# A change to a kernel

A Trainium2 kernel in Tile for eight cores. Each change is traced through the code before it is run; then its result is given, and at the end why.

## The inputs

From the reference program:

~~~python
kernel_name = 'mk_seq_postln_d1_jaxref_r4_b59cee'
_drawn_inputs = setup_float32
def setup_float32(seed: int=0):
    np.random.seed(seed)
    _w = jnp.asarray
    def _L0_attn_setup():
        import jax, jax.numpy as jnp
        import numpy as np
        IN_FEATURES = 512
        HEAD_NUM = 64
        D = IN_FEATURES // HEAD_NUM
        SCALE = float(np.sqrt(D))
        key = jax.random.key(0)
        ks = jax.random.split(key, 9)
        F = IN_FEATURES
        x = jax.random.normal(ks[0], (4, 256, F), dtype=jnp.float32)
        w = lambda k: jax.random.normal(k, (F, F), dtype=jnp.float32) * 0.02
        b = lambda k: jax.random.normal(k, (F,), dtype=jnp.float32) * 0.01
        return {'x': x, 'Wq': w(ks[1]), 'bq': b(ks[2]), 'Wk': w(ks[3]), 'bk': b(ks[4]), 'Wv': w(ks[5]), 'bv': b(ks[6]), 'Wo': w(ks[7]), 'bo': b(ks[8])}
    _L0_attn_in = _L0_attn_setup()
    def _L0_ffn_setup():
        import jax, jax.numpy as jnp
        import numpy as np
        TOPK = 6
        CAP = 256
        ROUTE_SCALE = 1.0
        key = jax.random.key(0)
        k = jax.random.split(key, 6)
        B, T, C = (2, 512, 512)
        E, H, HS = (64, 64, 128)
        std = 0.01
        return {'x': jax.random.normal(k[0], (B, T, C), jnp.float32), 'w_gate': jax.random.normal(k[1], (C, E), jnp.float32) * std, 'w_shared_up': jax.random.normal(k[2], (C, 2 * HS), jnp.float32) * std, 'w_shared_down': jax.random.normal(k[3], (HS, C), jnp.float32) * std, 'w_up': jax.random.normal(k[4], (E, C, 2 * H), jnp.float32) * std, 'w_down': jax.random.normal(k[5], (E, H, C), jnp.float32) * std}
    _L0_ffn_in = _L0_ffn_setup()
    _d = {'L0_attn_x': _L0_attn_in['x'], 'L0_attn_Wq': _L0_attn_in['Wq'], 'L0_attn_bq': _L0_attn_in['bq'], 'L0_attn_Wk': _L0_attn_in['Wk'], 'L0_attn_bk': _L0_attn_in['bk'], 'L0_attn_Wv': _L0_attn_in['Wv'], 'L0_attn_bv': _L0_attn_in['bv'], 'L0_attn_Wo': _L0_attn_in['Wo'], 'L0_attn_bo': _L0_attn_in['bo'], 'L0_ffn_w_gate': _L0_ffn_in['w_gate'], 'L0_ffn_w_shared_up': _L0_ffn_in['w_shared_up'], 'L0_ffn_w_shared_down': _L0_ffn_in['w_shared_down'], 'L0_ffn_w_up': _L0_ffn_in['w_up'], 'L0_ffn_w_down': _L0_ffn_in['w_down']}
    _x0 = _d['L0_attn_x']
    _d['L0_attn_x'] = jax.random.normal(jax.random.fold_in(jax.random.key(0), 1), (1, 2048, 512), dtype=_x0.dtype)
    del _x0
    return _d
def setup_float32(seed=0):
    import zlib
    import numpy as np
    out = dict(_drawn_inputs(seed))
    spreads = {}
    factors = {'L0_attn_Wq': 8.0,
     'L0_attn_bq': 8.0,
     'L0_attn_Wk': 8.0,
     'L0_attn_bk': 8.0,
     'L0_attn_Wv': 7.693,
     'L0_attn_bv': 8.0,
     'L0_attn_Wo': 6.288,
     'L0_attn_bo': 5.907,
     'L0_ffn_w_gate': 8.0,
     'L0_ffn_w_shared_up': 8.0,
     'L0_ffn_w_shared_down': 8.0,
     'L0_ffn_w_up': 8.0,
     'L0_ffn_w_down': 8.0}
    for name, (base, spread) in spreads.items():
        noise = np.random.default_rng([zlib.crc32(name.encode()), seed]).standard_normal(out[name].shape)
        drawn = base * np.exp(spread * noise) if base else spread * noise
        out[name] = jnp.asarray(drawn.astype(out[name].dtype))
    for name, factor in factors.items():
        out[name] = (out[name] * factor).astype(out[name].dtype)
    return out
def setup_inputs():
    return {k: jnp.asarray(v).astype(jnp.bfloat16) for k, v in setup_float32(0).items()}
~~~

## The kernel

This version passes the check below. Parts that the changes do not touch are left out, as marked.

~~~python
import heapq
import numpy as np
import concourse.bass as bass
import concourse.tile as tile
from concourse import mybir
D = mybir.dt
ACT = mybir.ActivationFunctionType
ALU = mybir.AluOpType
AX = mybir.AxisListType
GROUPS = [list(range(8))]
PSUM = bass.MemoryType.PSUM
def input_shard_spec():
    c8 = ("core_a", "core_b", "hbm")
    return {
        "L0_attn_Wq": (None, c8),
        "L0_attn_Wk": (None, c8),
        "L0_attn_Wv": (None, c8),
        "L0_attn_bq": (c8,),
        "L0_attn_bk": (c8,),
        "L0_attn_bv": (c8,),
    }
class Task:
    def __init__(self, eng, dur, fn, deps, prio, acq, rel, lat):
        self.eng, self.dur, self.fn, self.prio = eng, dur, fn, prio
        self.deps = [d for d in deps if d is not None]
        self.acq, self.rel, self.lat = acq, rel, lat
        self.end = None
class Plan:
    SAME = {"DVE": 0.13, "ACT": 0.13, "PE": 0.0}
    def __init__(self, res):
        self.tasks = []
        self.res = {k: [0.0] * v for k, v in res.items()}
    def add(self, eng, dur, fn, deps=(), prio=0, acq=None, rel=(), lat=0.0):
        t = Task(eng, dur, fn, deps, prio, acq, rel, lat)
        self.tasks.append(t)
        return t
    def order(self):
        pending = list(self.tasks)
        free = {}
        out = []
        while pending:
            cand = {}
            for t in pending:
                if any(d.end is None for d in t.deps):
                    continue
                r = max([d.end + d.lat + (self.SAME.get(t.eng, 0.0) if d.eng == t.eng else 0.2) for d in t.deps], default=0.0)
                if t.acq is not None:
                    pool = self.res[t.acq]
                    if not pool:
                        continue
                    r = max(r, min(pool))
                cand.setdefault(t.eng, []).append((max(r, 0.0 if t.eng[0] == "*" else free.get(t.eng, 0.0)), t))
            best = None
            for eng, lst in cand.items():
                s0 = min(s for s, _ in lst)
                s, t = min(((s, t) for s, t in lst if s <= s0 + (0.25 if t.prio < 25 else 1e-9)), key=lambda p: p[1].prio)
                if best is None or s < best[0]:
                    best = (s, t)
            assert best is not None, "no runnable step"
            s, t = best
            if t.acq is not None:
                self.res[t.acq].remove(min(self.res[t.acq]))
            t.start, t.end = s, s + t.dur
            free[t.eng] = t.end
            for r in t.rel:
                self.res[r].append(t.end + 0.15)
            pending.remove(t)
            out.append(t)
        return out
def kernel(tc, ins, outs):
    nc = tc.nc
    x = ins["L0_attn_x"][0]
    out = outs[0][0]
    SC = float(1.0 / np.sqrt(8.0))
    ET = mybir.EngineType
    sel_np = np.zeros((64, 128), np.float32)
    for r in range(8):
        sel_np[r * 8 : r * 8 + r, :] = 1.0
    sel_dram = nc.inline_tensor(sel_np, name="sel_table")
    slot_np = np.tile(np.arange(32, dtype=np.float32)[None, :] - 200.0, (128, 1))
    slot_dram = nc.inline_tensor(slot_np, name="slot_table")
    from contextlib import ExitStack
    with ExitStack() as es:
        cp = es.enter_context(tc.tile_pool(name="const", bufs=1))
        ptp = es.enter_context(tc.tile_pool(name="ptp", bufs=7))
        sm = es.enter_context(tc.tile_pool(name="small", bufs=2))
        wk = es.enter_context(tc.tile_pool(name="work", bufs=1))
        psA = es.enter_context(tc.tile_pool(name="psA", bufs=2, space=PSUM))
        psB = es.enter_context(tc.tile_pool(name="psB", bufs=3, space=PSUM))
        psC = es.enter_context(tc.tile_pool(name="psC", bufs=1, space=PSUM))
        es.enter_context(tc.manual_schedule(engines={ET.PE, ET.Activation, ET.DVE}))
        def bank(dt=D.float32, shape=(128, 512)):
            return psB.tile(list(shape), dt, tag="bank", name="bank")
        def big():
            return psA.tile([128, 1024], D.float32, tag="big", name="big")
        def accb():
            return psC.tile([128, 512], D.float32, tag="acc", name="acc")
        P = Plan({"bank": 3, "big": 2, "acc": 1, "pt": 7, "or": 4, "xg": 4})
        xsrc = x.rearrange("(t p) f -> p t f", p=128)
        xn = []
        for c in range(8):
            t = wk.tile([128, 2, 512], D.bfloat16, tag="xn", bufs=8, name=f"xn{c}")
# ... lines 103 to 105 left out
        wqk = cp.tile([128, 4, 128], D.bfloat16, name="wqk")
        wv = cp.tile([128, 4, 64], D.bfloat16, name="wv")
        nc.scalar.dma_start(out=wqk[:, :, 64:128], in_=ins["L0_attn_Wq"].rearrange("(p k) n -> p k n", k=4))
        nc.scalar.dma_start(out=wqk[:, :, 0:64], in_=ins["L0_attn_Wk"].rearrange("(p k) n -> p k n", k=4))
        bqk_b = cp.tile([128, 1], D.bfloat16, name="bqk_b")
# ... lines 111 to 113 left out
        bv_c = cp.tile([128, 64], D.bfloat16, name="bv_c")
        nc.scalar.dma_start(out=bv_c[:], in_=ins["L0_attn_bv"].rearrange("(o n) -> o n", o=1).to_broadcast([128, 64]))
        bo_c = cp.tile([128, 512], D.bfloat16, name="bo_c")
        nc.scalar.dma_start(out=bo_c[:], in_=ins["L0_attn_bo"].rearrange("(o n) -> o n", o=1).to_broadcast([128, 512]))
        identb = cp.tile([128, 128], D.bfloat16, name="identb")
        nc.gpsimd.memset(identb[:], 1.0)
# ... lines 120 to 123 left out
        wsrc = cp.tile([128, 512], D.bfloat16, name="wsrc")
        nc.vector.memset(wsrc[:], 0.0)
        Q2 = wk.tile([128, 2048], D.float16, tag="Q2", name="Q2")
        K2 = wk.tile([128, 2048], D.float16, tag="K2", name="K2")
        KB = wk.tile([128, 2, 512], D.float16, tag="KB", name="KB")
        vaug = wk.tile([128, 16, 65], D.float16, name="vaug")
        nc.vector.memset(vaug[:, :, 64:65], 1.0)
        identf = cp.tile([128, 128], D.float32, name="identf")
        nc.gpsimd.tensor_copy(identf[:], identb[:])
        onesb = cp.tile([128, 128], D.bfloat16, name="onesb")
        nc.gpsimd.memset(onesb[:], 1.0)
        ltri = cp.tile([128, 128], D.bfloat16, name="ltri")
# ... lines 136 to 140 left out
        eps = cp.tile([128, 1], D.float32, name="eps")
        nc.gpsimd.memset(eps[:], 1e-5)
        zz = cp.tile([128, 64], D.float32, name="zz")
        nc.gpsimd.memset(zz[:], 0.0)
        magic = cp.tile([128, 1], D.float32, name="magic")
        nc.gpsimd.memset(magic[:], 1.5)
        bqk = cp.tile([128, 1], D.float32, name="bqk")
        bqs = cp.tile([128, 1], D.float32, name="bqs")
        G = {}
        T = {}
        def step(key, eng, dur, fn, deps=(), **kw):
            T[key] = P.add(eng, dur, fn, [T[d] for d in deps], **kw)
            return T[key]
        def pec(cols):
            return cols * 0.00051
        for c in range(8):
            step(("x", c), f"*x{c}", 3.0 + 0.8 * c, lambda: None)
        def bias_fn():
            nc.vector.tensor_copy(bqk[:], bqk_b[:])
            nc.vector.tensor_scalar_mul(bqs[:], bqk[:], SC)
# ... lines 161 to 164 left out
        KLP, VMP, VMB = 26, 20, "bank"
        EVS = {(0,0),(0,1),(1,0),(1,1),(2,0),(2,1),(3,0),(3,1)}
        def EVD(c, half):
            return (c, half) in EVS
        def tr_fn(c, half):
            if half == 0:
                xT[c] = wk.tile([128, 4, 512], D.bfloat16, tag="xT", bufs=4, name=f"xT{c}")
            pt = psA.tile([128, 2048], D.bfloat16, tag="big", name="big")
            for j in range(2):
                for kt in range(4):
                    nc.tensor.transpose(
                        pt[:, (j * 4 + kt) * 128 : (j * 4 + kt) * 128 + 128],
                        xn[2 * c + half][:, j, :].rearrange("p (a k) -> p k a", k=4)[:, kt, :],
                        identb[:],
                    )
            G["tr", c, half] = pt
        def ev_fn(c, half):
            dst = xT[c][:, :, half * 256 : half * 256 + 256].rearrange("p k (j a) -> p j k a", j=2)
            src = G["tr", c, half][:, 0:1024].rearrange("p (j k a) -> p j k a", j=2, k=4)
            if EVD(c, half):
                nc.vector.tensor_copy(dst, src)
            else:
                nc.scalar.copy(dst, src)
        def qk_fn(c):
            pq = G["qk", c] = bank()
            for kt in range(4):
                nc.tensor.matmul(pq[:], lhsT=wqk[:, kt, :], rhs=xT[c][:, kt, :], start=(kt == 0), stop=(kt == 3))
        def v_fn(c):
            pv = G["v", c] = bank() if VMB == "bank" else big()
            for j in range(4):
                for kt in range(4):
                    nc.tensor.matmul(
                        pv[:, j * 64 : j * 64 + 64],
                        lhsT=xT[c][:, kt, j * 128 : j * 128 + 128],
                        rhs=wv[:, kt, :],
                        start=(j == 0 and kt == 0),
                        stop=(j == 3 and kt == 3),
                        skip_group_check=True,
                    )
        def cs(c):
            return slice(512 * c, 512 * c + 512)
        def kev_fn(c):
            nc.scalar.activation(K2[0:64, cs(c)], G["qk", c][0:64, :], ACT.Identity, bias=bqk[0:64, :])
        def kb_fn(c):
            nc.gpsimd.tensor_copy(KB[64:128, c // 2, :], K2[0:64, cs(c)])
        def klo_fn(c):
            nc.vector.scalar_tensor_tensor(
                out=K2[64:128, cs(c)], in0=G["qk", c][0:64, :], scalar=bqk[0:64, :], in1=K2[0:64, cs(c)],
                op0=ALU.add, op1=ALU.subtract,
            )
        def one_fn(c):
            nc.gpsimd.memset(K2[96:97, cs(c)], 1.0)
        def qev_fn(c):
            nc.scalar.activation(Q2[64:128, cs(c)], G["qk", c][64:128, :], ACT.Identity, scale=SC, bias=bqs[64:128, :])
        def qd_fn(c):
            if c == 0:
                nc.vector.tensor_scalar(
                    out=Q2[0:64, cs(c)], in0=G["qk", c][64:128, :], scalar1=SC, scalar2=bqs[64:128, :],
                    op0=ALU.mult, op1=ALU.add,
                )
            else:
                nc.gpsimd.tensor_copy(Q2[0:64, cs(c)], Q2[64:128, cs(c)])
        def vev_fn(c):
            nc.scalar.copy(
                vaug[:, 4 * c : 4 * c + 4, 0:64], G["v", c][:, 0:256].rearrange("p (j f) -> p j f", j=4)
            )
        for c in range(4):
            for half in range(2):
                deps = [("x", 2 * c + half)]
                step(("tr", c, half), "PE", pec(1024), lambda c=c, h=half: tr_fn(c, h), deps, prio=10 + c, acq="big")
                on_dve = EVD(c, half)
                step(
                    ("ev", c, half), "DVE" if on_dve else "ACT", 0.6 if on_dve else 0.9,
                    lambda c=c, h=half: ev_fn(c, h), [("tr", c, half)], prio=10 + c, rel=["big"],
                )
            ev = [("ev", c, 0), ("ev", c, 1)]
# ... lines 241 to 243 left out
            if c == 0:
                step(("qd", c), "DVE", 0.6, lambda c=c: qd_fn(c), [("qev", c)], prio=10 + c)
            else:
                step(("qd", c), "POOL", 0.55, lambda c=c: qd_fn(c), [("qev", c)], prio=20 + c)
            step(
                ("klo", c), "DVE", 0.6, lambda c=c: klo_fn(c), [("kev", c), ("qd", c)], prio=KLP + c, rel=["bank"]
            )
            step(("one", c), "POOL", 0.3, lambda c=c: one_fn(c), [("klo", c)], prio=24 + c)
            if c % 2 == 1:
                step(("kb", c), "POOL", 0.55, lambda c=c: kb_fn(c), [("kev", c)], prio=19 + c)
        for c in range(4):
            ev = [("ev", c, 0), ("ev", c, 1)]
            step(("vm", c), "PE", 0.6, lambda c=c: v_fn(c), ev + ["wl", ("qk", 3)], prio=VMP + c, acq=VMB)
            step(("vev", c), "ACT", 0.3, lambda c=c: vev_fn(c), [("vm", c)], prio=VMP + c, rel=[VMB])
        def lw_fn():
            wo_b = wk.tile([128, 4, 512], D.bfloat16, tag="xT", bufs=4, name="wo_b")
            nc.sync.dma_start(out=wo_b[:], in_=ins["L0_attn_Wo"].rearrange("(k p) n -> p k n", p=128))
            wg_b = cp.tile([128, 4, 64], D.bfloat16, name="wg_b")
            nc.sync.dma_start(out=wg_b[:], in_=ins["L0_ffn_w_gate"].rearrange("(p k) n -> p k n", k=4))
            sel = cp.tile([8, 128], D.float32, name="sel")
            nc.sync.dma_start(out=sel[:], in_=sel_dram[bass.ds(pid * 8, 8), :])
            slotf = cp.tile([128, 32], D.float32, name="slotf")
            nc.sync.dma_start(out=slotf[:], in_=slot_dram[:, :])
            slotb = cp.tile([128, 32], D.bfloat16, name="slotb")
            nc.gpsimd.tensor_copy(slotb[:], slotf[:])
            G.update(slotb=slotb)
            xo = [cp.tile([128, 512], D.bfloat16, name=f"xo{h}") for h in range(2)]
            for h in range(2):
                nc.sync.dma_start(out=xo[h][:], in_=x[bass.ds(pid * 128 + h * 1024, 128), :])
            wsu = cp.tile([128, 4, 256], D.bfloat16, name="wsu")
            nc.sync.dma_start(out=wsu[:], in_=ins["L0_ffn_w_shared_up"].rearrange("(p k) n -> p k n", k=4))
            wsd = cp.tile([128, 512], D.bfloat16, name="wsd")
            nc.sync.dma_start(out=wsd[:], in_=ins["L0_ffn_w_shared_down"][:, :])
            wu, wd = [], []
            for g in range(8):
                t = cp.tile([128, 8, 4, 128], D.bfloat16, name=f"wu{g}")
# ... lines 280 to 283 left out
            for g in range(4):
                t = cp.tile([128, 8, 512], D.bfloat16, name=f"wd{g}")
# ... lines 286 to 290 left out
            wo = [wk.tile([128, 2, 512], D.float32r, tag="wo", bufs=2, name=f"wo{i}") for i in range(2)]
            for i in range(2):
                nc.gpsimd.tensor_copy(wo[i][:], wo_b[:, 2 * i : 2 * i + 2, :])
            wg = cp.tile([128, 4, 64], D.float32, name="wg")
            nc.gpsimd.tensor_copy(wg[:], wg_b[:])
            selb = cp.tile([8, 128], D.bfloat16, name="selb")
            nc.gpsimd.tensor_copy(selb[:], sel[:])
            xob = [cp.tile([128, 512], D.float32, name=f"xob{h}") for h in range(2)]
# ... lines 299 to 302 left out
        feats = [wk.tile([128, 8, 64], D.float32, tag="or", bufs=4, name=f"feats{h}") for h in range(2)]
        fr = [wk.tile([128, 8, 64], D.float32, tag="or", bufs=4, name=f"fr{h}") for h in range(2)]
        mx = cp.tile([128, 16, 2], D.float32, name="mx")
        P1E = 0
        CH = [(0, 2), (2, 3), (5, 3), (8, 3), (11, 3), (14, 2)]
        def p1_mm(j, u):
            ps = G["p1", j, u] = big()
            nc.tensor.matmul(
                ps[:, 0:512], lhsT=Q2[0:64, j * 128 : j * 128 + 128], rhs=K2[0:64, 1024 * u : 1024 * u + 512],
                start=True, stop=True,
            )
            nc.tensor.matmul(
                ps[:, 512:1024], lhsT=Q2[64:128, j * 128 : j * 128 + 128], rhs=KB[64:128, u, :],
                start=True, stop=True,
            )
        def p1_red(j, u):
            nc.vector.tensor_reduce(out=mx[:, j, u : u + 1], in_=G["p1", j, u][:], axis=AX.X, op=ALU.max)
# ... lines 320 to 326 left out
        def mr_red(c):
            j0, n = CH[c]
            G["m4", c] = sm.tile([128, 4], D.bfloat16, tag="m4", name="m4")
            nc.vector.tensor_reduce(out=G["m4", c][:, 0:n], in_=mx[:, j0 : j0 + n, :], axis=AX.X, op=ALU.max)
        def mr_tr(c):
            pm = G["pm", c] = bank(D.bfloat16, (128, 1024))
            for j in range(CH[c][1]):
                nc.tensor.transpose(pm[0:1, j * 128 : j * 128 + 128], G["m4", c][:, j : j + 1], identb[:])
        def mr_ev(c):
            j0, n = CH[c]
            nc.scalar.mul(Q2[96:97, j0 * 128 : (j0 + n) * 128], G["pm", c][0:1, 0 : n * 128], -1.0)
        def s_fn(c, tt):
            j0, n = CH[c]
            ps = G["s", c, tt] = bank()
            nc.tensor.matmul(
                ps[:, 0 : n * 128], lhsT=K2[:, tt * 128 : tt * 128 + 128],
                rhs=Q2[:, j0 * 128 : (j0 + n) * 128], start=True, stop=True,
            )
        def e_fn(c, tt):
            n = CH[c][1]
            pt = G["pt", c, tt] = ptp.tile([128, 384], D.float16, tag="pt", name="pt")
            nc.scalar.activation(pt[:, 0 : n * 128], G["s", c, tt][:, 0 : n * 128], ACT.Exp)
# ... lines 349 to 361 left out
        def n_fn(c):
            j0, n = CH[c]
            accv = G["acc", c][:, 0 : n * 65].rearrange("p (j f) -> p j f", j=n)
            rc = sm.tile([128, 4, 1], D.float32, tag="rc", name="rc")
            nc.vector.reciprocal(rc[:, 0:n], accv[:, :, 64:65])
            nc.vector.tensor_tensor(
                out=feats[c // 3][:, j0 % 8 : j0 % 8 + n, :],
                in0=accv[:, :, 0:64],
                in1=rc[:, 0:n].to_broadcast([128, n, 64]),
                op=ALU.mult,
            )
        def nb_fn(c):
            j0, n = CH[c]
            f = feats[c // 3][:, j0 % 8 : j0 % 8 + n, :]
            nc.gpsimd.tensor_tensor(out=f, in0=f, in1=bv_c[:].unsqueeze(1).to_broadcast([128, n, 64]), op=ALU.add)
# ... lines 377 to 400 left out
        def a2a_fn(h):
            with tc.collective(replica_groups=GROUPS, shared_outs=[fr[h][:]], sems=1) as cc:
                (r,) = cc.sems
                inc = cc.remote_dma_broadcast_einops(fr[h][:], feats[h][:], remote_sem=r, rearrange="R p S f -> S p R f")
                cc.wait_inc(r, inc, acquire=[fr[h][:]])
        for h in range(2):
            step(("a2a", h), "*cc", 3.0 + (2.0 if h == 0 else 0.5), lambda h=h: a2a_fn(h), [("nb", 3 * h + i) for i in range(3)])
        x1 = [cp.tile([128, 512], D.float32, name=f"x1_{h}") for h in range(2)]
        x1T = [cp.tile([128, 4, 128], D.bfloat16, name=f"x1T{h}") for h in range(2)]
        def pbank(h):
            return big() if h == 0 else bank()
        def pa_tr(h):
            pf = G["pf", h] = pbank(h)
            fv = fr[h][:].rearrange("p r f -> p (r f)")
            for kt in range(4):
                nc.tensor.transpose(pf[:, kt * 128 : kt * 128 + 128], fv[:, kt * 128 : kt * 128 + 128], identf[:])
        def pa_ev(h):
            G["fT", h] = sm.tile([128, 4, 128], D.float32r, tag="fx", bufs=1, name="fT")
            nc.scalar.copy(G["fT", h][:], G["pf", h][:, 0:512].rearrange("p (k a) -> p k a", k=4))
        def pa_wo(h):
            pw = G["pw", h] = pbank(h)
            for kt in range(4):
                nc.tensor.matmul(pw[:, 0:512], lhsT=G["fT", h][:, kt, :], rhs=G["wo"][kt // 2][:, kt % 2, :], start=(kt == 0), stop=(kt == 3))
        def pa_add(h):
            G["y", h] = sm.tile([128, 512], D.float32, tag="y", bufs=1, name="y")
            nc.vector.tensor_tensor(out=G["y", h][:], in0=G["pw", h][:, 0:512], in1=G["xo"][h][:], op=ALU.add)
        def ln_stats(key, src):
            st = sm.tile([128, 6], D.float32, tag="lnst", name="st")
            nc.vector.bn_stats(out=st[:], in_=src())
            G["mv", key] = sm.tile([128, 2], D.float32, tag="lnmv", name="mv")
            nc.vector.bn_aggr(out=G["mv", key][:], in_=st[:])
        def ln_newton(key):
            rs = G["rs", key] = sm.tile([128, 1], D.float32, tag="lnrs", name="rs")
            ve = G["ve", key] = sm.tile([128, 1], D.float32, tag="lnve", name="ve")
            nc.vector.tensor_scalar_add(ve[:], G["mv", key][:, 1:2], 1e-5)
            ri = rs[:].bitcast(D.int32)
            nc.vector.tensor_scalar(out=ri, in0=ve[:].bitcast(D.int32), scalar1=1, scalar2=None, op0=ALU.logical_shift_right)
            nc.vector.tensor_scalar(out=ri, in0=ri, scalar1=-1.0, scalar2=float(0x5F3759DF), op0=ALU.mult, op1=ALU.add)
        def ln_newton2(key):
            rs, ve = G["rs", key], G["ve", key]
            w = sm.tile([128, 1], D.float32, tag="lnw", name="w")
            for _ in range(3):
                nc.gpsimd.tensor_tensor(out=w[:], in0=rs[:], in1=rs[:], op=ALU.mult)
                nc.gpsimd.tensor_tensor(out=w[:], in0=w[:], in1=ve[:], op=ALU.mult)
                nc.gpsimd.tensor_scalar(out=w[:], in0=w[:], scalar1=-0.5, scalar2=1.5, op0=ALU.mult, op1=ALU.add)
                nc.gpsimd.tensor_tensor(out=rs[:], in0=rs[:], in1=w[:], op=ALU.mult)
        def ln_sqrt(key):
            G["sd", key] = sm.tile([128, 1], D.float32, tag="lnsd", name="sd")
            nc.scalar.activation(G["sd", key][:], G["mv", key][:, 1:2], ACT.Sqrt, bias=eps[:])
        def ln_recip(key):
            G["rs", key] = sm.tile([128, 1], D.float32, tag="lnrs", name="rs")
            nc.vector.reciprocal(G["rs", key][:], G["sd", key][:])
        def ln_norm(key, dst, src):
            nc.vector.tensor_scalar(
                out=dst, in0=src, scalar1=G["mv", key][:, 0:1], scalar2=G["rs", key][:],
                op0=ALU.subtract, op1=ALU.mult,
            )
        def pb_tr(h):
            px = G["px", h] = pbank(h)
            for kt in range(4):
                nc.tensor.transpose(
                    px[:, kt * 128 : kt * 128 + 128],
                    x1[h][:].rearrange("p (a k) -> p k a", k=4)[:, kt, :],
                    identf[:],
                )
        def pb_ev1(h):
            nc.scalar.copy(x1T[h][:], G["px", h][:, 0:512].rearrange("p (k a) -> p k a", k=4))
        def pb_ev2(h):
            G["xf", h] = sm.tile([128, 4, 128], D.float32, tag="fx", bufs=1, name="xf")
            nc.vector.tensor_copy(G["xf", h][:], G["px", h][:, 0:512].rearrange("p (k a) -> p k a", k=4))
        def pg_mm(h):
            pg = G["pg", h] = pbank(h)
            for kt in range(4):
                nc.tensor.matmul(
                    pg[:, 0:64], lhsT=G["xf", h][:, kt, :], rhs=G["wg"][:, kt, :], start=(kt == 0), stop=(kt == 3)
                )
        msk = [cp.tile([128, 64], D.bfloat16, name=f"msk{h}") for h in range(2)]
        wgt = [cp.tile([128, 64], D.float32, name=f"wgt{h}") for h in range(2)]
        cnt = [cp.tile([1, 64], D.bfloat16, name=f"cnt{h}") for h in range(2)]
        cntr = [cp.tile([8, 64], D.bfloat16, name=f"cntr{h}") for h in range(2)]
        def g_tanh(h):
            G["gs", h] = sm.tile([128, 64], D.float32, tag="gs", name="gs")
            nc.scalar.activation(G["gs", h][:], G["pg", h][:, 0:64], ACT.Tanh, scale=0.5)
        def g_top(h):
            s = G["gs", h]
            nc.vector.tensor_scalar(out=s[:], in0=s[:], scalar1=0.5, scalar2=0.5, op0=ALU.mult, op1=ALU.add)
            t8 = sm.tile([128, 8], D.float32, tag="t8", name="t8")
            nc.vector.max(out=t8[:], in_=s[:])
            gt = sm.tile([128, 64], D.float32, tag="ggt", name="ggt")
            ngt = sm.tile([128, 1], D.float32, tag="gngt", name="gngt")
            nc.vector.tensor_scalar(out=gt[:], in0=s[:], scalar1=t8[:, 5:6], scalar2=None, op0=ALU.is_gt)
            eq = sm.tile([128, 64], D.float32, tag="geq", name="geq")
            nc.vector.tensor_scalar(out=eq[:], in0=s[:], scalar1=t8[:, 5:6], scalar2=None, op0=ALU.is_equal)
            nc.vector.tensor_reduce(out=ngt[:], in_=gt[:], axis=AX.X, op=ALU.add)
            pre = sm.tile([128, 64], D.float32, tag="gpre", name="gpre")
# ... lines 496 to 503 left out
        def g_wgt(h):
            s = G["gs", h]
            ws = sm.tile([128, 1], D.float32, tag="gws", name="gws")
            nc.vector.tensor_tensor(out=s[:], in0=s[:], in1=msk[h][:], op=ALU.mult)
            nc.vector.tensor_reduce(out=ws[:], in_=s[:], axis=AX.X, op=ALU.add)
            nc.vector.reciprocal(ws[:], ws[:])
            nc.vector.tensor_scalar_mul(wgt[h][:], s[:], ws[:])
        def c_mm(h):
            G["pc", h] = pbank(h)
            nc.tensor.matmul(G["pc", h][0:1, 0:64], lhsT=onesb[:, 0:1], rhs=msk[h][:], start=True, stop=True)
        def c_ev(h):
            nc.scalar.copy(cnt[h][:], G["pc", h][0:1, 0:64])
        def c_ag(h):
            with tc.collective(replica_groups=GROUPS, shared_outs=[cntr[h][:]], sems=1) as cc:
                (r,) = cc.sems
                inc = cc.remote_dma_broadcast_einops(cntr[h][:], cnt[h][:], remote_sem=r, repeat="R p e -> S (R p) e")
                cc.wait_inc(r, inc, acquire=[cntr[h][:]])
        def g2_mm(h):
            pp = G["pp", h] = pbank(h)
            nc.tensor.matmul(pp[:, 0:64], lhsT=ltri[:], rhs=msk[h][:], start=True, stop=False)
            if h == 1:
                nc.tensor.matmul(pp[:, 0:64], lhsT=onesb[0:8, :], rhs=cntr[0][:], start=False, stop=False)
            nc.tensor.matmul(pp[:, 0:64], lhsT=G["selb"][:], rhs=cntr[h][:], start=False, stop=True)
        def grouped(t):
            return t[:].rearrange("p (Q b i) -> p Q i b", Q=8, b=2)
        def natural(t):
            return t.rearrange("p (Q i b) -> p Q i b", Q=8, b=2)
        wf = [cp.tile([128, 64], D.float32, name=f"wf{h}") for h in range(2)]
        wfg = [cp.tile([128, 64], D.bfloat16, name=f"wfg{h}") for h in range(2)]
        def g2_wf(h):
            nc.vector.scalar_tensor_tensor(
                out=wf[h][:], in0=G["pp", h][:, 0:64], scalar=256.0, in1=wgt[h][:], op0=ALU.is_lt, op1=ALU.mult
            )
            nc.vector.tensor_copy(grouped(wfg[h]), natural(wf[h][:]))
        loc = [cp.tile([128, 64], D.float32, name=f"loc{h}") for h in range(2)]
        locg = [cp.tile([128, 64], D.bfloat16, name=f"locg{h}") for h in range(2)]
        flag = [cp.tile([1, 1], D.int32, name=f"flag{h}") for h in range(2)]
        def gl_mm(h):
            G["pl", h] = pbank(h)
            nc.tensor.matmul(G["pl", h][:, 0:64], lhsT=ltri[:], rhs=msk[h][:], start=True, stop=True)
        def gl_m(h):
            nc.vector.scalar_tensor_tensor(
                out=loc[h][:], in0=G["pl", h][:, 0:64], scalar=-200.0, in1=msk[h][:], op0=ALU.add, op1=ALU.mult
            )
            nc.vector.tensor_copy(grouped(locg[h]), natural(loc[h][:]))
        def flag_fn(h):
            fm = sm.tile([1, 1], D.float32, tag="fm", name="fm")
            nc.vector.tensor_reduce(out=fm[:], in_=cnt[h][:], axis=AX.X, op=ALU.max)
            nc.vector.tensor_copy(flag[h][:], fm[:])
        for h in range(2):
            p0 = 20 if h == 0 else 22
            PB = "big" if h == 0 else "bank"
            step(("pa_tr", h), "PE", 0.84, lambda h=h: pa_tr(h), [("a2a", h)] + [("p1r", 12, 1)] * (h == 0), prio=p0, acq=PB)
            step(("pa_ev", h), "ACT", 0.48, lambda h=h: pa_ev(h), [("pa_tr", h)], prio=p0, rel=[PB])
            step(("pa_wo", h), "PE", pec(2048), lambda h=h: pa_wo(h), [("pa_ev", h), "lw"], prio=p0, acq=PB)
            step(("pa_add", h), "DVE", 0.6, lambda h=h: pa_add(h), [("pa_wo", h)], prio=p0, rel=[PB])
            step(("l1s", h), "DVE", 0.75, lambda h=h: ln_stats(("a", h), lambda: G["y", h][:]), [("pa_add", h)], prio=p0)
            if h == 0:
                step(("l1q", h), "DVE", 0.5, lambda h=h: ln_newton(("a", h)), [("l1s", h)], prio=p0)
                step(("l1r", h), "POOL", 2.0, lambda h=h: ln_newton2(("a", h)), [("l1q", h)], prio=p0)
            else:
                step(("l1q", h), "ACT", 2.8, lambda h=h: ln_sqrt(("a", h)), [("l1s", h)], prio=p0)
                step(("l1r", h), "DVE", 0.2, lambda h=h: ln_recip(("a", h)), [("l1q", h)], prio=p0)
            step(("l1n", h), "DVE", 0.6, lambda h=h: ln_norm(("a", h), x1[h][:], G["y", h][:]), [("l1r", h)], prio=p0)
            step(("pb_tr", h), "PE", 0.84, lambda h=h: pb_tr(h), [("l1n", h)], prio=p0, acq=PB)
            step(("pb_e1", h), "ACT", 0.48, lambda h=h: pb_ev1(h), [("pb_tr", h)], prio=p0)
            step(("pb_e2", h), "DVE", 0.6, lambda h=h: pb_ev2(h), [("pb_e1", h)], prio=p0, rel=[PB])
            step(("pg", h), "PE", 0.5, lambda h=h: pg_mm(h), [("pb_e2", h), "lw"], prio=p0, acq=PB)
            step(("gtanh", h), "ACT", 0.15, lambda h=h: g_tanh(h), [("pg", h)], prio=p0, rel=[PB])
            step(("gtop", h), "DVE", 1.8, lambda h=h: g_top(h), [("gtanh", h)], prio=p0)
            step(("gwgt", h), "DVE", 0.8, lambda h=h: g_wgt(h), [("gtop", h)], prio=p0)
            step(("cmm", h), "PE", 0.05, lambda h=h: c_mm(h), [("gtop", h)], prio=p0, acq=PB)
            step(("cev", h), "ACT", 0.1, lambda h=h: c_ev(h), [("cmm", h)], prio=p0, rel=[PB])
            step(("cag", h), "*cc", 3.0, lambda h=h: c_ag(h), [("cev", h)])
            step(
                ("g2mm", h), "PE", 0.15, lambda h=h: g2_mm(h), [("cag", h), ("cag", 0)], prio=p0, acq=PB
            )
            step(("g2wf", h), "DVE", 0.2, lambda h=h: g2_wf(h), [("g2mm", h), ("gwgt", h)], prio=p0, rel=[PB])
            step(("glmm", h), "PE", 0.05, lambda h=h: gl_mm(h), [("gtop", h)], prio=p0, acq=PB)
            step(("glm", h), "DVE", 0.4, lambda h=h: gl_m(h), [("glmm", h)], prio=p0, rel=[PB])
            step(("flag", h), "DVE", 0.35, lambda h=h: flag_fn(h), [("cev", h)], prio=p0)
        Hs = [cp.tile([128, 128], D.bfloat16, name=f"Hs{h}") for h in range(2)]
        x1b = [cp.tile([128, 512], D.bfloat16, name=f"x1b{h}") for h in range(2)]
        hT = [cp.tile([128, 8, 128], D.bfloat16, name=f"hT{h}") for h in range(2)]
        oh, ohw, xg, oT = {}, {}, {}, {}
        def x1b_fn(h):
            nc.gpsimd.tensor_copy(x1b[h][:], x1[h][:])
        def oh_fn(h, q):
            if q % 2 == 0:
                oh[h, q // 2] = wk.tile([128, 32, 32], D.bfloat16, tag="xn", bufs=8, name=f"oh{h}{q}")
            nc.vector.tensor_tensor(
                out=oh[h, q // 2][:, 16 * (q % 2) : 16 * (q % 2) + 16, :],
                in0=locg[h][:, 16 * q : 16 * q + 16].unsqueeze(2).to_broadcast([128, 16, 32]),
                in1=G["slotb"][:].unsqueeze(1).to_broadcast([128, 16, 32]), op=ALU.is_equal,
            )
        def ohw_fn(h, k):
            ohw[h, k] = wk.tile([128, 32, 32], D.bfloat16, tag="xn", bufs=8, name=f"ohw{h}{k}")
            nc.gpsimd.tensor_tensor(
                out=ohw[h, k][:], in0=oh[h, k][:],
                in1=wfg[h][:, 32 * k : 32 * k + 32].unsqueeze(2).to_broadcast([128, 32, 32]), op=ALU.mult,
            )
        def ga_fn(h, q, k2):
            if k2 == 0:
                xg[h, q] = wk.tile([128, 4, 512], D.bfloat16, tag="xT", bufs=4, name=f"xg{h}{q}")
            ps = G["ga", h, q, k2] = big()
            for i in range(2):
                nc.tensor.matmul(
                    ps[:, 512 * i : 512 * i + 512],
                    lhsT=x1b[h][:].rearrange("p (a k) -> p k a", k=4)[:, 2 * k2 + i, :],
                    rhs=oh[h, q // 2][:, 16 * (q % 2) : 16 * (q % 2) + 16, :].rearrange("p e s -> p (e s)"),
                    start=True, stop=True,
                )
        def ge_fn(h, q, k2):
            dst = xg[h, q][:, 2 * k2 : 2 * k2 + 2, :].rearrange("p k s -> p (k s)")
            (nc.scalar.copy if k2 == 0 else nc.vector.tensor_copy)(dst, G["ga", h, q, k2][:])
        def um_fn(h, q):
            ps = G["u", h, q] = bank()
            for g in range(4):
                Q, b = 2 * q + g // 2, g % 2
                for kt in range(4):
                    for i in range(4):
                        e = 8 * Q + 2 * i + b
                        o = (4 * g + i) * 32
                        nc.tensor.matmul(
                            ps[32 * i : 32 * i + 32, 128 * g : 128 * g + 128], lhsT=xg[h, q][:, kt, o : o + 32],
                            rhs=G["wu"][e // 8][:, e % 8, kt, :],
                            start=(g == 0 and kt == 0), stop=(g == 3 and kt == 3), skip_group_check=True,
                        )
        def ua_fn(h, q):
            sg = G["sg", h, q] = sm.tile([128, 4, 64], D.bfloat16, tag="sg", bufs=3, name="sg")
            nc.scalar.activation(sg[:], G["u", h, q][:].rearrange("p (g n) -> p g n", g=4)[:, :, 0:64], ACT.Silu)
        def ux_fn(h, q):
            hq = G["hq", h, q] = sm.tile([128, 4, 64], D.bfloat16, tag="hq", bufs=2, name="hq")
            nc.vector.tensor_tensor(
                out=hq[:], in0=G["u", h, q][:].rearrange("p (g n) -> p g n", g=4)[:, :, 64:128], in1=G["sg", h, q][:],
                op=ALU.mult,
            )
        def ht_fn(h, q):
            pt = G["ht", h, q] = bank(D.bfloat16, (128, 1024))
            for k in range(2):
                nc.tensor.transpose(
                    pt[:, 128 * k : 128 * k + 128],
                    G["hq", h, q][:, 2 * k : 2 * k + 2, :].rearrange("p g n -> p (g n)"), identb[:],
                )
        def he_fn(h, q):
            nc.vector.tensor_copy(
                hT[h][:, 2 * q : 2 * q + 2, :].rearrange("p k s -> p (k s)"), G["ht", h, q][:, 0:256]
            )
        def dm_fn(h, Q):
            ps = G["d", h, Q] = big()
            for b in range(2):
                for i in range(4):
                    nc.tensor.matmul(
                        ps[32 * i : 32 * i + 32, 512 * b : 512 * b + 512],
                        lhsT=hT[h][64 * b : 64 * b + 64, Q, 32 * i : 32 * i + 32],
                        rhs=G["wd"][Q // 2][64 * b : 64 * b + 64, 4 * (Q % 2) + i, :],
                        start=True, stop=True, skip_group_check=True,
                    )
        def de_fn(h, Q):
            o = G["or", h, Q] = wk.tile([128, 1024], D.bfloat16, tag="or", bufs=4, name="orr")
            (nc.scalar.copy if DEA(Q) else nc.vector.tensor_copy)(o[:], G["d", h, Q][:])
        def DEA(Q):
            return Q % 4 != 3
        def ot_fn(h, k):
            pt = G["ot", h, k] = bank(D.bfloat16, (128, 1024))
            w = ohw[h, k][:].rearrange("p e s -> p (e s)")
            for g in range(8):
                nc.tensor.transpose(pt[:, 128 * g : 128 * g + 128], w[:, 128 * g : 128 * g + 128], identb[:])
        def oe_fn(h, k):
            if k == 0:
                oT[h] = wk.tile([128, 16, 128], D.bfloat16, tag=("Q2", "K2")[h], name=f"oT{h}")
            nc.vector.tensor_copy(
                oT[h][:, 8 * k : 8 * k + 8, :].rearrange("p g t -> p (g t)"), G["ot", h, k][:]
            )
        def cm_fn(h, Q):
            if Q == 0:
                G["po", h] = accb()
                nc.tensor.matmul(G["po", h][:], lhsT=Hs[h][:], rhs=G["wsd"][:], start=True, stop=False)
            for b in range(2):
                nc.tensor.matmul(
                    G["po", h][:], lhsT=oT[h][:, 2 * Q + b, :], rhs=G["or", h, Q][:, 512 * b : 512 * b + 512],
                    start=False, stop=(Q == 7 and b == 1),
                )
        def us_mm(h):
            ps = G["us", h] = bank()
            for which in range(2):
                for kt in range(4):
                    nc.tensor.matmul(
                        ps[:, which * 128 : which * 128 + 128], lhsT=G["wsu"][:, kt, which * 128 : which * 128 + 128],
                        rhs=x1T[h][:, kt, :],
                        start=(which == 0 and kt == 0), stop=(which == 1 and kt == 3), skip_group_check=True,
                    )
        def us_act(h):
            sg = G["sgs", h] = sm.tile([128, 4, 64], D.bfloat16, tag="sg", bufs=3, name="sg")
            nc.scalar.activation(sg[:, 0:2, :].rearrange("p a b -> p (a b)"), G["us", h][:, 128:256], ACT.Silu)
        def us_mul(h):
            nc.vector.tensor_tensor(
                out=Hs[h][:], in0=G["us", h][:, 0:128], in1=G["sgs", h][:, 0:2, :].rearrange("p a b -> p (a b)"),
                op=ALU.mult,
            )
        ovw = cp.tile([128, 64], D.float32, name="ovw")
        ovs = cp.tile([128, 128], D.bfloat16, name="ovs")
        ovh = cp.tile([128, 128], D.bfloat16, name="ovh")
        def over_fn(h):
            rv = nc.values_load(
                flag[h][:], engines={ET.PE, ET.Activation, ET.DVE}, min_val=0, max_val=128,
                skip_runtime_bounds_check_because="a count of 128 tokens' selections of one expert",
            )
            with tc.If(rv > 32):
                nc.vector.scalar_tensor_tensor(
                    out=ovw[:], in0=loc[h][:], scalar=-168.0, in1=wf[h][:], op0=ALU.is_ge, op1=ALU.mult
                )
                nc.vector.tensor_tensor(out=ovw[:], in0=ovw[:], in1=msk[h][:], op=ALU.mult)
                ps = accb()
                for e in range(64):
                    b = e % 2
                    for kt in range(4):
                        nc.tensor.matmul(
                            ps[:, 0:128], lhsT=G["wu"][e // 8][:, e % 8, kt, :], rhs=x1T[h][:, kt, :],
                            start=(kt == 0), stop=(kt == 3),
                        )
                    nc.scalar.activation(ovs[64:128, :], ps[0:64, 0:128], ACT.Silu)
                    nc.vector.tensor_tensor(
                        out=ovh[64 * b : 64 * b + 64, :], in0=ps[64:128, 0:128], in1=ovs[64:128, :], op=ALU.mult
                    )
                    nc.tensor.matmul(
                        ps[:], lhsT=ovh[64 * b : 64 * b + 64, :],
                        rhs=G["wd"][e // 16][64 * b : 64 * b + 64, (e % 16) // 2, :], start=True, stop=True,
                    )
                    nc.vector.scalar_tensor_tensor(
                        out=x1[h][:], in0=ps[:], scalar=ovw[:, e : e + 1], in1=x1[h][:], op0=ALU.mult, op1=ALU.add
                    )
        def l2_add(h):
            G["y2", h] = sm.tile([128, 512], D.float32, tag="y", bufs=1, name="y")
            nc.vector.tensor_tensor(out=G["y2", h][:], in0=G["po", h][:], in1=x1[h][:], op=ALU.add)
        def l2_norm(h, q):
            og = G["og", h, q] = cp.tile([128, 256], D.bfloat16, name=f"og{h}{q}")
            ln_norm(("b", h), og[:], G["y2", h][:, 256 * q : 256 * q + 256])
        def fin(h, q):
            tag = "wo" if h == 0 else ("Q2", "K2")[q]
            o = wk.tile([128, 8, 256], D.bfloat16, tag=tag, bufs=2 if h == 0 else 1, name=f"oall{h}{q}")
            with tc.collective(replica_groups=GROUPS, shared_outs=[o[:]], sems=1) as cc:
                (r,) = cc.sems
                inc = cc.remote_dma_broadcast_einops(o[:], G["og", h, q][:], remote_sem=r, repeat="R p f -> S p R f")
                cc.wait_inc(r, inc, acquire=[o[:]])
            dst = out[h * 1024 : (h + 1) * 1024, 256 * q : 256 * q + 256].rearrange("(r p) f -> p r f", p=128)
            for i in range(2):
                nc.sync.dma_start(out=dst[:, 4 * i : 4 * i + 4], in_=o[:, 4 * i : 4 * i + 4])
        last_e = ("e", 5, 15)
        for h in range(2):
            p0 = 200 + 100 * h
            step(("x1b", h), "POOL", 0.65, lambda h=h: x1b_fn(h), [("l1n", h)], prio=20)
            step(("usm", h), "PE", pec(1024), lambda h=h: us_mm(h), [("pb_e1", h), ("e", 5, 10)], prio=p0 + 40, acq="bank")
            step(("usa", h), "ACT", 0.2, lambda h=h: us_act(h), [("usm", h), last_e], prio=p0 + 40)
            step(("usx", h), "DVE", 0.2, lambda h=h: us_mul(h), [("usa", h)], prio=p0 + 40, rel=["bank"])
            for q in range(4):
                step(("oh", h, q), "DVE", 0.6, lambda h=h, q=q: oh_fn(h, q), [("glm", h), "lw", ("tr", 3, 1)], prio=p0)
                for k2 in range(2):
                    step(
                        ("ga", h, q, k2), "PE", pec(1024), lambda h=h, q=q, k2=k2: ga_fn(h, q, k2),
                        [("oh", h, q), ("x1b", h), "lw"],
                        prio=p0 + 1 + q, acq="big",
                    )
                    step(
                        ("ge", h, q, k2), "ACT" if k2 == 0 else "DVE", 0.92 if k2 == 0 else 1.13,
                        lambda h=h, q=q, k2=k2: ge_fn(h, q, k2), [("ga", h, q, k2)] + ([("um", 0, q)] if h else []),
                        prio=p0 + 1 + q, rel=["big"],
                    )
                step(
                    ("um", h, q), "PE", 1.15, lambda h=h, q=q: um_fn(h, q), [("ge", h, q, 0), ("ge", h, q, 1)],
                    prio=p0 + 1 + q, acq="bank",
                )
                step(("ua", h, q), "ACT", 0.28, lambda h=h, q=q: ua_fn(h, q), [("um", h, q), last_e], prio=p0 + 1 + q)
                step(("ux", h, q), "DVE", 0.35, lambda h=h, q=q: ux_fn(h, q), [("ua", h, q)], prio=p0 + 1 + q, rel=["bank"])
                step(("ht", h, q), "PE", 0.14, lambda h=h, q=q: ht_fn(h, q), [("ux", h, q)], prio=p0 + 1 + q, acq="bank")
                step(("he", h, q), "DVE", 0.22, lambda h=h, q=q: he_fn(h, q), [("ht", h, q)], prio=p0 + 1 + q, rel=["bank"])
            for k in range(2):
                step(
                    ("ohw", h, k), "POOL", 1.1, lambda h=h, k=k: ohw_fn(h, k),
                    [("g2wf", h), ("oh", h, 2 * k), ("oh", h, 2 * k + 1)], prio=p0,
                )
                step(
                    ("ot", h, k), "PE", 0.55, lambda h=h, k=k: ot_fn(h, k), [("ohw", h, k)], prio=p0 + 20, acq="bank"
                )
                step(
                    ("oe", h, k), "DVE", 0.62, lambda h=h, k=k: oe_fn(h, k), [("ot", h, k), ("s", 5, 15)],
                    prio=p0 + 20, rel=["bank"],
                )
            step(
                ("over", h), "*ov", 0.0, lambda h=h: over_fn(h),
                [("flag", h), ("g2wf", h), last_e] + ([("l2a", 0)] if h else []), lat=0.5,
            )
            for Q in range(8):
                step(("dm", h, Q), "PE", 0.35, lambda h=h, Q=Q: dm_fn(h, Q), [("he", h, Q // 2)], prio=p0 + 10 + Q, acq="big")
                step(
                    ("de", h, Q), "ACT" if DEA(Q) else "DVE", 0.92 if DEA(Q) else 1.13, lambda h=h, Q=Q: de_fn(h, Q),
                    [("dm", h, Q)], prio=p0 + 10 + Q, acq="or", rel=["big"],
                )
                step(
                    ("cm", h, Q), "PE", pec(1024) + (0.27 if Q == 0 else 0.0), lambda h=h, Q=Q: cm_fn(h, Q),
                    [("de", h, Q), ("oe", h, Q // 4)] + ([("cm", h, Q - 1)] if Q else [("usx", h), ("over", h)]),
                    prio=p0 + 30 + Q, acq="acc" if Q == 0 else None, rel=["or"],
                )
            step(("l2a", h), "DVE", 0.6, lambda h=h: l2_add(h), [("cm", h, 7)], prio=7, rel=["acc"])
            step(("l2s", h), "DVE", 0.75, lambda h=h: ln_stats(("b", h), lambda: G["y2", h][:]), [("l2a", h)], prio=7)
            step(("l2q", h), "ACT", 2.8, lambda h=h: ln_sqrt(("b", h)), [("l2s", h)], prio=7)
            step(("l2r", h), "DVE", 0.2, lambda h=h: ln_recip(("b", h)), [("l2q", h)], prio=7)
            for q in range(2):
                step(("l2n", h, q), "DVE", 0.35, lambda h=h, q=q: l2_norm(h, q), [("l2r", h)], prio=7)
                step(("fin", h, q), "*cc", 7.0, lambda h=h, q=q: fin(h, q), [("l2n", h, q), ("s", 5, 15)])
        wps = accb()
        for _ in range(8):
            nc.tensor.matmul(wps[:], lhsT=wsrc[:, 0:128], rhs=wsrc[:], start=True, stop=True)
        seq = P.order()
        pe_end = 0.0
        for t in seq:
            if t.eng == "PE":
                gap = t.start - pe_end
                if pe_end > 0.0 and t.start < T["av", 0, 0].start and gap > 0.35:
                    for _ in range(int((gap - 0.08) / 0.27)):
                        nc.tensor.matmul(wps[:], lhsT=wsrc[:, 0:128], rhs=wsrc[:], start=True, stop=True)
                pe_end = t.end
            t.fn()
~~~

## The check

Each version is built for the chip and then run in the instruction-level simulator with its race detector on. The run must end, and the outputs must be finite and agree with the reference within bounds. A version can fail by a data race, a semaphore race, a deadlock, NaN or inf, wrong values, a read of memory that it has not written, or a refusal by the build. The simulator fills memory that was never written with NaN and refuses most reads of bytes that still belong to an earlier tile. Tile gives a tile its slot at its first write; tiles of one tag take their slots in the order in which the code first writes them, while other ready work may be reordered; a deadlock over slots is found when the kernel is built.

## Change 1, to the kernel above

~~~diff
--- before.py
+++ after.py
@@ -7,6 +7,7 @@
 ACT = mybir.ActivationFunctionType
 ALU = mybir.AluOpType
 AX = mybir.AxisListType
+SLOTS = 32
 GROUPS = [list(range(8))]
 PSUM = bass.MemoryType.PSUM
 def input_shard_spec():
@@ -78,6 +79,7 @@
         sel_np[r * 8 : r * 8 + r, :] = 1.0
     sel_dram = nc.inline_tensor(sel_np, name="sel_table")
     slot_np = np.tile(np.arange(32, dtype=np.float32)[None, :] - 200.0, (128, 1))
+    slot_np[:, SLOTS:] = 999.0
     slot_dram = nc.inline_tensor(slot_np, name="slot_table")
     from contextlib import ExitStack
     with ExitStack() as es:
@@ -702,37 +704,47 @@
                 op=ALU.mult,
             )
         ovw = cp.tile([128, 64], D.float32, name="ovw")
-        ovs = cp.tile([128, 128], D.bfloat16, name="ovs")
-        ovh = cp.tile([128, 128], D.bfloat16, name="ovh")
         def over_fn(h):
             rv = nc.values_load(
                 flag[h][:], engines={ET.PE, ET.Activation, ET.DVE}, min_val=0, max_val=128,
                 skip_runtime_bounds_check_because="a count of 128 tokens' selections of one expert",
             )
-            with tc.If(rv > 32):
+            with tc.If(rv > SLOTS):
                 nc.vector.scalar_tensor_tensor(
-                    out=ovw[:], in0=loc[h][:], scalar=-168.0, in1=wf[h][:], op0=ALU.is_ge, op1=ALU.mult
+                    out=ovw[:], in0=loc[h][:], scalar=SLOTS - 200.0, in1=wf[h][:], op0=ALU.is_ge, op1=ALU.mult
                 )
                 nc.vector.tensor_tensor(out=ovw[:], in0=ovw[:], in1=msk[h][:], op=ALU.mult)
-                ps = accb()
-                for e in range(64):
-                    b = e % 2
+                ps = big()
+                acc = accb()
+                for g in range(16):
                     for kt in range(4):
                         nc.tensor.matmul(
-                            ps[:, 0:128], lhsT=G["wu"][e // 8][:, e % 8, kt, :], rhs=x1T[h][:, kt, :],
+                            ps[:, 0:512].rearrange("p (e n) -> p e n", e=4), lhsT=x1T[h][:, kt, :],
+                            rhs=G["wu"][g // 2][:, 4 * (g % 2) : 4 * (g % 2) + 4, kt, :],
                             start=(kt == 0), stop=(kt == 3),
                         )
-                    nc.scalar.activation(ovs[64:128, :], ps[0:64, 0:128], ACT.Silu)
+                    u = ps[:, 0:512].rearrange("p (e n) -> p e n", e=4)
+                    sg = sm.tile([128, 4, 64], D.bfloat16, tag="ov3", bufs=1, name="sg")
+                    nc.scalar.activation(sg[:], u[:, :, 0:64], ACT.Silu)
+                    ov = sm.tile([128, 4, 64], D.float32, tag="ov", bufs=1, name="ov")
+                    nc.vector.tensor_tensor(out=ov[:], in0=u[:, :, 64:128], in1=sg[:], op=ALU.mult)
                     nc.vector.tensor_tensor(
-                        out=ovh[64 * b : 64 * b + 64, :], in0=ps[64:128, 0:128], in1=ovs[64:128, :], op=ALU.mult
+                        out=ov[:], in0=ov[:], in1=ovw[:, 4 * g : 4 * g + 4].unsqueeze(2).to_broadcast([128, 4, 64]),
+                        op=ALU.mult,
                     )
-                    nc.tensor.matmul(
-                        ps[:], lhsT=ovh[64 * b : 64 * b + 64, :],
-                        rhs=G["wd"][e // 16][64 * b : 64 * b + 64, (e % 16) // 2, :], start=True, stop=True,
-                    )
-                    nc.vector.scalar_tensor_tensor(
-                        out=x1[h][:], in0=ps[:], scalar=ovw[:, e : e + 1], in1=x1[h][:], op0=ALU.mult, op1=ALU.add
-                    )
+                    for k in range(2):
+                        nc.tensor.transpose(
+                            ps[:, 512 + 128 * k : 640 + 128 * k], ov[:, 2 * k : 2 * k + 2, :].rearrange("p e n -> p (e n)"),
+                            identf[:],
+                        )
+                    oh2 = sm.tile([128, 2, 128], D.bfloat16, tag="ov2", bufs=1, name="ov2")
+                    nc.vector.tensor_copy(oh2[:].rearrange("p k t -> p (k t)"), ps[:, 512:768])
+                    for k in range(2):
+                        nc.tensor.matmul(
+                            acc[:], lhsT=oh2[:, k, :], rhs=G["wd"][g // 4][:, 2 * (g % 4) + k, :],
+                            start=(g == 0 and k == 0), stop=(g == 15 and k == 1),
+                        )
+                nc.vector.tensor_tensor(out=x1[h][:], in0=acc[:], in1=x1[h][:], op=ALU.add)
         def l2_add(h):
             G["y2", h] = sm.tile([128, 512], D.float32, tag="y", bufs=1, name="y")
             nc.vector.tensor_tensor(out=G["y2", h][:], in0=G["po", h][:], in1=x1[h][:], op=ALU.add)
@@ -791,7 +803,8 @@
                 )
             step(
                 ("over", h), "*ov", 0.0, lambda h=h: over_fn(h),
-                [("flag", h), ("g2wf", h), last_e] + ([("l2a", 0)] if h else []), lat=0.5,
+                [("flag", h), ("g2wf", h), ("x1b", h), last_e, ("l2a", 0) if h else ("n", 5)], lat=0.5,
+                acq="big", rel=["big"],
             )
             for Q in range(8):
                 step(("dm", h, Q), "PE", 0.35, lambda h=h, Q=Q: dm_fn(h, Q), [("he", h, Q // 2)], prio=p0 + 10 + Q, acq="big")
~~~

### Trace

1. The diff, hunk by hunk.
 - `SLOTS = 32`: a module constant.
 - `slot_np[:, SLOTS:] = 999.0`: edits the host table behind `slot_dram`.
 - `over_fn`: drops `ovs` and `ovh`. The branch test and the `is_ge` scalar use `SLOTS`. It takes `ps = big()` (psA, two banks) beside `acc = accb()` (psC, one bank), and new `small` tags `ov3`, `ov`, `ov2` with bufs=1. The 64-trip loop becomes 16 groups of four experts, with one add into `x1[h]` at the end.
 - The `over` step: adds deps `("x1b", h)` and, for h=0, `("n", 5)`, plus `acq="big", rel=["big"]`.

2. Constants. `slot_np` has shape (128, 32), so `[:, 32:]` is an empty slice and no value changes. `SLOTS - 200.0` is -168.0 and `rv > SLOTS` is `rv > 32`. All three match the old numbers.

3. Up matmul. `lhsT=x1T[h][:, kt, :]` is [128 features, 128 tokens]. The rhs `G["wu"][g // 2][:, 4 * (g % 2) : 4 * (g % 2) + 4, kt, :]` is [128, 4, 128].
 - g=0: tile 0, experts 0..3. g=7: tile 3, slots 4..7, experts 28..31. g=15: tile 7, slots 4..7, experts 60..63. These agree with `G["wu"][e // 8][:, e % 8, kt, :]`.
 - The output is 4 x 128 = 512 fp32, which is 2 KiB, one bank. The PSUM page caps one matmul output at one bank, and this fits exactly. The rearranged output has the same [128, 4, 128] shape as the rhs.
 - Is the contraction order right? `x1T` kt holds features 4a+kt, and `pb_tr` and the old code use the same pairing with `wu`.

4. Activation. The old code put Silu on output rows 0:64 and multiplied by rows 64:128. The new code has those outputs as columns 0:64 and 64:128 of each expert. `sg` is [128, 4, 64], written in full by ACT before DVE reads it. The DVE multiply has one PSUM input, `u`, and one SBUF input. The next multiply has both inputs in SBUF, `ov` and a broadcast of `ovw`, both starting at partition 0. For g=15 the slice is 60:64 of 64 columns. Weighting before the down matmul is linear, so it equals the old weighting afterwards, apart from a bf16 rounding.

5. Transposes. `ov[:, 2*k : 2*k+2, :]` is [128 tokens, 128], fp32, contiguous; `identf` is fp32 and the output is fp32 PSUM. Columns are 512..639 for k=0 and 640..767 for k=1, inside the second bank of `big`. Does the second transpose's flag harm the first? By the PSUM page `first_mm` clears bits, not data, and nothing accumulates there, so both blocks stay readable. `oh2` is then filled in full from 512:768, cast to bf16.

6. Down matmul. Row 64*b+n of `oh2[:, k, :]` belongs to expert e = 4g+2k+b.
 - g=0, k=1: experts 2 and 3, `wd[0][:, 1, :]`. Old index: (2 % 16)//2 = 1.
 - g=7, k=0: experts 28 and 29, `wd[1][:, 6, :]`. Old: 28//16 = 1, 12//2 = 6.
 - g=15, k=1: experts 62 and 63, `wd[3][:, 7, :]`. Old: 3 and 14//2 = 7.
 Contracting all 128 rows sums the two experts of the pair, both already weighted. `start` is set only at g=0, k=0 and `stop` only at g=15, k=1. Does the up matmul's `start` of each group clear `acc`'s bits? It clears its own bank, and `acc` lies in psC, so the sum survives.

7. Bank sharing inside the group. ACT and DVE read bank 0 of `ps`, PE writes bank 1, DVE copies bank 1, and PE returns to bank 0 for the next group. Are ACT and PE ever on one bank unordered? Every pair goes through the same tile `ps`, whose accesses Tile orders per bank. `ov`, `ov2` and `ov3` with one slot each make group g+1 wait for readers issued in group g, which all precede it. No cycle arises.

8. Engines in the branch. `values_load` names PE, Activation and DVE. The new body uses matmul and transpose, `scalar.activation`, and vector ops only, so no engine without the register takes part.

9. `x1[h]`. It is changed once, after group 15. `x1b_fn` on POOL reads it; `("x1b", h)` now places that read earlier in program order, so the added terms do not enter the dispatch input. `l2_add` follows `("cm", h, 7)`, which follows `over`.

10. `acc`. For h=0 the slot was last held by attention chunk 5. `n_fn(5)` is its reader and `("n", 5)` comes first. The `step` line for that key and `av_fn` are in left-out lines. For h=1, `("l2a", 0)` reads `G["po", 0]` first. `cm(h,0)` depends on `over`, so it cannot hold `acc` while the branch wants it.

11. `big` in the plan. `acq="big"` at duration 0 means `over` is placed only when a slot has been returned by a task already emitted, so Tile finds a slot whose readers stand earlier. Can the plan starve? The cycle would be: `de` 0..3 hold all four `or`, `dm` 4 and 5 hold both `big`, `de` 4 waits for `or`, `cm` 0 waits for `over`, and `over` waits for `big`.
 - h=0: `dm(0,4)` needs `he(0,2)`, behind three rounds of `oh`, `ga`, `ge`, `um` and `ua`, the last behind `last_e`. From `glm` this is about 8 µs or more. `g2wf` follows `gtop` by roughly 4.5 µs (`cmm`, `cev`, a 3.0 `cag`, `g2mm`), and `n5` follows `last_e` shortly.
 - h=1: `over(1)` waits for `l2a(0)`. `glm(1)` lies behind `a2a(1)`, itself after `nb` 5, and a long layer-norm and gate chain of near 15 µs with latencies. `dm(1,5)` comes some 9 µs later still. `cm(0,7)` has higher priority (237 against 315) and should be through by then.
 The full `order()` run cannot be done by hand with lines missing, so this cycle is unlikely rather than excluded.

12. Space. The new tags take 512 + 1024 + 512 bytes per partition; `ovs` and `ovh` return 512. Growth is about 1.5 KiB. The full sum cannot be formed. PSUM gets no new tag: 2 x 2 + 3 + 1 = 8 banks.

13. Weighing. Indices, shapes, operands and accumulation all close. The riskiest new access is `ps = big()` inside the branch; `acq="big", rel=["big"]` on the `over` step closes it. What remains is a small chance of a plan or slot deadlock from step 11. The forecast is that the version passes.

Verdict before the run: it passes the check (chance of passing: 81 in 100).

### Result

The version passed the check.

## Why change 1 passed

A near version deadlocked:

~~~text
concourse.bass_interp.DeadlockException: Deadlock detected!
Tile sg_2383 (needed by I-2374, BassTileConditionalBlock from kernel.py::712) is waiting for a slot of tag 'sg' (without tag= or offset=, a tile's tag is its name) of pool 'small' (bufs=3); only 2 of that tag's slots are held (by sg_2165, sg_2367), but this control-flow block can't start until as many are free as its body uses.
If the tiles on a line above must be live at the same time, raise bufs= for their tag or give some of them another tag.
Core 0, ins I-2621, InstMatmult from kernel.py::629 deadlocked waiting for instruction I-2374, BassTileConditionalBlock from kernel.py::712 to start in instruction I-2621
[cut]
~~~

From that version to this one:

~~~diff
--- before.py
+++ after.py
@@ -725,5 +725,5 @@
                         )
                     u = ps[:, 0:512].rearrange("p (e n) -> p e n", e=4)
-                    sg = sm.tile([128, 4, 64], D.bfloat16, tag="sg", bufs=3, name="sg")
+                    sg = sm.tile([128, 4, 64], D.bfloat16, tag="ov3", bufs=1, name="sg")
                     nc.scalar.activation(sg[:], u[:, :, 0:64], ACT.Silu)
                     ov = sm.tile([128, 4, 64], D.float32, tag="ov", bufs=1, name="ov")
~~~

The easiest place to break is a scratch tile allocated inside `with tc.If(rv > SLOTS):`. The message states the rule: a control-flow block can't start until as many slots of a tag are free as its body uses.

The near version allocated `sg` there with `tag="sg", bufs=3`, the tag that `ua_fn` and `us_act` also use. `sg_2165` and `sg_2367` held two of the three slots; the one left was fewer than the body uses, so the block could not start. I-2621 (InstMatmult) was waiting for the block I-2374. Likely a reader that would free a held `sg` (`ux_fn` or `us_mul`) stands behind the block in a fixed engine order; the message names neither reader. The plan's `order()` has no resource for `sg`, so nothing there placed `over` when the tag was empty.

Here `tag="ov3", bufs=1` is used only in the body, as are `ov` and `ov2`, so no outside reader holds a slot before `over_fn(0)`, and for h=1 the only earlier holders lie in the earlier block.

The body's other two allocations share tags with outside code. `big()` is guarded by `acq="big", rel=["big"]`; `accb()` by `("n", 5)` for h=0 and `("l2a", 0)` for h=1. The indexing, bank use and weighting hold as traced.

On a chip. No chip run of this version is shown, and a pass in the simulator leaves that open.

The trace in hindsight. The forecast was right. Step 11 decided most: it asked for a `big` slot whose readers stand before `over`, which is the right test. Step 7 closed `ov3` only by the order of groups inside the body; it did not ask whether code outside holds the tag when the block starts, the very point on which the near version failed. Recounted: new tags 512 + 1024 + 512 bytes, 512 returned, growth 1536; g=7, k=0 gives `wd[1][:, 6, :]`; priorities 237 and 315. The pass settles step 11's doubt about plan starvation for this build. Step 10 rested on the left-out `step` line of `("n", 5)`; step 11's timings were estimates.

To carry over. When a change allocates tiles inside a Tile `If`, check for each tag whether tiles outside hold its slots when the block must start, and whether their last readers stand before the block in the fixed engine order; a tag private to the body removes the question of outside holders.
